# A change to a kernel

A Trainium2 kernel in raw Bass. Each change is traced through the code before it is run; then its result is given, and at the end why.

## The inputs

From the reference program:

~~~python
kernel_name = 'mk_gnn_resnorm_d2_gnn_r8_7613c3'
~~~

The reference program's inputs, by name, type and shape:

~~~text
x: float32 [12500, 32]
src: int32 [212500]
dst: int32 [212500]
edge_attr_32: float32 [212500, 32]
edge_type_86: int32 [212500]
L0_gnn_W1: float32 [96, 64]
L0_gnn_b1: float32 [64]
L0_gnn_W2: float32 [64, 32]
L0_gnn_b2: float32 [32]
L1_gnn_weight: float32 [16, 32, 32]
L1_gnn_w_comp: float32 [86, 16]
L1_gnn_self_loop_weight: float32 [32, 32]
L1_gnn_A1_w: float32 [32, 32]
L1_gnn_A1_b: float32 [32]
L1_gnn_A2_w: float32 [32, 32]
L1_gnn_A2_b: float32 [32]
L1_gnn_rel_emb: float32 [86, 32]
~~~

## The kernel

This version passes the check below. Parts that the changes do not touch are left out, as marked.

~~~python
from contextlib import ExitStack
import numpy as np
import concourse.bass as bass
from concourse import mybir
P = 128
N_NODES, N_EDGES = 12500, 212500
F = 32
HID = 64
BASES = 16
STREAMS = 4
LEN = 512
TILES = LEN // P
SLOTS = STREAMS * TILES
STEPS = -(-N_EDGES // (STREAMS * LEN))
STEPS += -STEPS % 8
STREAM = STEPS * LEN
EDGES = STREAMS * STREAM
ROW = EDGES // P
NODE_COLS = -(-N_NODES // P)
NODES = P * NODE_COLS
CHUNK = 14
CHUNKS = NODE_COLS // CHUNK
GROUPS = [(a, min(a + 4, CHUNK)) for a in range(0, CHUNK, 4)]
SHIFT = 16384
SEARCH = 11
SEARCHES = (NODE_COLS + 1) // SEARCH
EARLY_COLS = 5 * SEARCH - 1
HALVES = [(0, 1024), (1024, ROW)]
PARTS = 3
KCH = BASES // 4
BIG = 3.0e38
EPS = 1e-5
PRE = 8
C_BANK = [(2, 3, 6)[n % 3] for n in range(SLOTS - 1)] + [3]
C_FREE = [max(m for m in range(-SLOTS, n) if C_BANK[m % SLOTS] == C_BANK[n]) + 1 for n in range(SLOTS)]
G_BUFS = 8
IN_FLIGHT = 3
TURNS = ((5, 6, 8, 9), 11, 0)
LATE_TURNS = ((9, 11, 13, 14), 15, 2)
ZERO = 2 * ROW
N_ZERO = EDGES * F // (P * ZERO)
LATE = 2 * STREAMS * LEN + G_BUFS * LEN + 2 * STREAMS * LEN
LATE = max(LATE, ZERO + 3 * ROW + ROW + 1 + (NODE_COLS + 1) * P // 2)
fp32, bf16, i32 = mybir.dt.float32, mybir.dt.bfloat16, mybir.dt.int32
ALU = mybir.AluOpType
ACT = mybir.ActivationFunctionType
AX = mybir.AxisListType
def bc(ap, shape, axis):
    return ap.unsqueeze(axis).broadcast_to(shape)
class Step:
    def __init__(self, unroll, i, off):
        self.unroll, self.i, self.off = unroll, i, off
        self.known = isinstance(i, int)
        self.at = i * unroll + off
    def plus(self, n):
        return Step(self.unroll, self.i, self.off + n)
    def slot(self, n):
        return self.off % n
    def earlier(self, n):
        return self.i * (self.unroll // n) + self.off // n
    def exists(self):
        return not self.known or 0 <= self.at < STEPS
def run_steps(eng, body, unroll):
    for off in range(unroll):
        body(Step(unroll, 0, off))
    with eng.Fori(1, STEPS // unroll - 1) as i:
        for off in range(unroll):
            body(Step(unroll, i, off))
    for off in range(unroll):
        body(Step(unroll, STEPS // unroll - 1, off))
def build(nc, t):
    ctx = ExitStack()
    with ctx:
        def sb(name, shape, dt=fp32):
            return ctx.enter_context(nc.sbuf_tensor(name, shape, dt))
        def dram(name, shape, dt=fp32):
            return nc.dram_tensor(name, shape, dt, kind="Internal").ap()
        def sem(name):
            return ctx.enter_context(nc.semaphore(name))
        keep_dram = dram("keep_dram", [EDGES], bf16)
        type_dram = dram("type_dram", [EDGES], bf16)
        spread = dram("spread", [EDGES + NODES, F])
        max_rows = dram("max_rows", [EDGES, F])
        sum_rows = dram("sum_rows", [EDGES, 2 * F])
        h_dram = dram("h_dram", [NODES, 4 * F])
        y_dram = dram("y_dram", [NODES, F])
        ident = sb("ident", [P, P])
        w1 = sb("w1", [P, 3, 2, P])
        w2 = sb("w2", [P, 2, P])
        b1 = sb("b1", [P, 1])
        b2 = sb("b2", [P, F])
        a1w = sb("a1w", [P, F])
        a1b = sb("a1b", [P, 1])
# ... lines 94 to 109 left out
        early = sb("early", [P, 3 * NODE_COLS * F])
# ... lines 111 to 113 left out
        dst_i = early[:, 0:ROW].bitcast(i32)
        prev_i = early[:, ROW:2 * ROW].bitcast(i32)
        type_i = early[:, 2 * ROW:3 * ROW].bitcast(i32)
        keep_b = early[:, 3 * ROW:3 * ROW + ROW // 2].bitcast(bf16)
        type_b = early[:, 3 * ROW + ROW // 2:4 * ROW].bitcast(bf16)
        sel_f = early[:, 4 * ROW:4 * ROW + 2 * KCH * P].rearrange("p (k n) -> p k n", n=P)
        head = sb("head", [P, 1], i32)
        step_98 = sb("step_98", [P, P])
        minus_col = sb("minus_col", [P, NODE_COLS + 1])
        head_f = sb("head_f", [P, 1])
        head_col = sb("head_col", [P, NODE_COLS + 1])
        node_less = sb("node_less", [P, NODE_COLS + 1])
        rows_below = sb("rows_below", [P, NODE_COLS + 1])
# ... lines 127 to 143 left out
        node_c = sb("node_c", [P, CHUNK, F])
        stat_a = sb("stat_a", [P, CHUNK])
        stat_b = sb("stat_b", [P, CHUNK])
        stat_c = sb("stat_c", [P, CHUNK])
        last_rows = sb("last_rows", [P, 2, CHUNK, 2 * F])
        src_idx = sb("src_idx", [P, PRE, SLOTS], i32)
        xg = sb("xg", [P, 2, SLOTS, 4 * F])
        xg0 = xg[:, :, :, :].rearrange("p a k (b f) -> p (a k b f)", f=F).rearrange(
            "p (u k f) -> p u k f", u=PRE, f=F)
        ea = sb("ea", [P, 2, LEN])
        sp_in = sb("sp_in", [P, 2, SLOTS, F])
        keep = sb("keep", [P, 4, LEN], bf16)
        fresh = sb("fresh", [P, 2, LEN], bf16)
# ... lines 157 to 162 left out
        at = [0]
        def part(n):
            at[0] += n
            return late[:, at[0] - n:at[0]]
# ... lines 167 to 172 left out
        at[0] = 0
        zero = part(ZERO)
        lift = part(ROW)
        lift_parts = part(ROW + 1).bitcast(bf16).rearrange("p (c n) -> p c n", c=2)
        below = part((NODE_COLS + 1) * P // 2).bitcast(bf16).rearrange("p (t n) -> p t n", n=P)
        counted = part(ROW).bitcast(bf16).rearrange("p (u n) -> p u n", u=2)
        block_i = part(ROW).bitcast(i32)
        comp = sb("comp", [P, 2, 2, LEN], bf16)
        query, score, wmsg = (hid[:, k // 2, k % 2, :] for k in range(3))
        weight = xt
        node_t = hid[:, 1, 1, :]
        psum = ctx.enter_context(nc.psum_tensor("psum", [P, 8, 512], fp32))
        bank = [psum[:, i, :] for i in range(8)]
        loaded = sem("loaded")
        heads_in = sem("heads_in")
        search_in = sem("search_in")
        edges_in = sem("edges_in")
        filled = sem("filled")
        zeroed = sem("zeroed")
        parted = sem("parted")
# ... lines 193 to 204 left out
        dve_done = sem("dve_done")
# ... lines 206 to 227 left out
        gathered = [[sem(f"gathered{n}_{u}") for u in range((PRE, 2)[n])] for n in range(2)]
# ... lines 229 to 248 left out
        weight_ready = sem("weight_ready")
        coef_done = sem("coef_done")
        prod_ready = sem("prod_ready")
        msg_done = sem("msg_done")
        wmsg_ready = sem("wmsg_ready")
        src_copied = sem("src_copied")
        pool_issued = sem("pool_issued")
        waits_passed = {nc.sync: sem("sp_passed"), nc.gpsimd: sem("pool_passed")}
        N_CONST = 16
        N_SEARCH = 8
        block = ctx.enter_context(nc.Block())
        def wait_count(eng, s, semaphore, count):
            if s.known and count <= 0:
                return
            eng.wait_ge(semaphore, count)
            if not s.known and eng in waits_passed:
                eng.sem_inc(waits_passed[eng], 1)
        def wait_in(eng, s, semaphores, each=16):
            wait_count(eng, s, semaphores[s.slot(len(semaphores))], (s.earlier(len(semaphores)) + 1) * each)
        def wait_out(eng, s, semaphores, each=16):
            wait_count(eng, s, semaphores[s.slot(len(semaphores))], s.earlier(len(semaphores)) * each)
        def wait_step(eng, s, semaphore, each=1, lag=0, more=0):
            wait_count(eng, s, semaphore, (s.at - lag + 1) * each + more)
        found = [psum[:, 4 * u:4 * u + 4, :].rearrange("p b n -> p (b n)")[:, 0:ROW] for u in range(2)]
        rows_found = [psum[:, 4 * u + 3, 256:256 + NODE_COLS + 1] for u in range(2)]
        spread_v = spread[0:EDGES, :].rearrange("(s p k) f -> s p k f", s=STEPS, p=P)
        spread_heads = spread[0:STREAMS, :]
        max_v = max_rows.rearrange("(s p k) f -> s p k f", s=STEPS, p=P)
        sum_v = sum_rows.rearrange("(s p k) f -> s p k f", s=STEPS, p=P)
        keep_v = keep_dram.rearrange("(g s n) -> s g n", g=STREAMS, s=STEPS)
        type_v = type_dram.rearrange("(g s n) -> s g n", g=STREAMS, s=STEPS)
        ea_v = t["edge_t"].rearrange("p (s n) -> s p n", s=STEPS)
        idx_v = t["src_t"]
        h_nodes = h_dram.rearrange("(p t) (c f) -> p t c f", p=P, f=F)
        y_nodes = y_dram.rearrange("(p t) f -> p t f", p=P)
        full = N_NODES // NODE_COLS
        tail = N_NODES - full * NODE_COLS
        out_full = t["out"][0:full * NODE_COLS, :].rearrange("(p t) f -> p t f", p=full)
        out_tail = t["out"][full * NODE_COLS:, :].rearrange("(p t) f -> p t f", p=1)
        def border_rows(eng, table, n):
            ends = table[EDGES - STREAMS:EDGES, 0:F]
            eng.dma_start(border[:, :, :], ends.partition_broadcast(P)).then_inc(border_in[n], 16)
        @block.sync
        def _(sp):
            def index_load0(s):
                wait_out(sp, s, gathered[0], 16 * SLOTS)
                sp.dma_start(src_idx[:, s.slot(PRE), :], idx_v[s.at]).then_inc(idx_in[0][s.slot(PRE)], 16)
            for off in range(PRE):
                index_load0(Step(PRE, 0, off))
            sp.dma_start(heads4[:, :], t["heads4"]).then_inc(heads_in, 16)
            sp.dma_start(dst_i, t["dst_rows"]).then_inc(search_in, 16)
            sp.dma_start(block_i, t["block_rows"]).then_inc(search_in, 16)
            for tile, name in ((head, "head"), (step_98, "step_98"), (minus_col, "minus_col"),
                               (node_less, "node_less"), (node_half, "node_half"),
                               (spare_id, "spare_id")):
                sp.dma_start(tile[:, :], t[name]).then_inc(search_in, 16)
            sp.dma_start(prev_i, t["prev_rows"]).then_inc(edges_in, 16)
            sp.dma_start(type_i, t["type_rows"]).then_inc(edges_in, 16)
            for tile, name in ((row_id, "row_id"),
                               (ident, "ident"), (w1, "w1"), (w2, "w2"), (b1, "b1"), (a1w, "a1w"),
                               (a1b, "a1b"), (a2w, "a2w"), (self_w, "self_w"), (basis, "basis"),
                               (ones_blk, "ones_blk"), (sel_f, "sel"), (x, "x_nodes")):
                every = tuple(slice(None) for _ in tile.shape)
                sp.dma_start(tile[every], t[name]).then_inc(loaded, 16)
            sp.dma_start(b2[:, :], t["b2"].partition_broadcast(P)).then_inc(loaded, 16)
            sp.dma_start(a2b[:, :], t["a2b"].partition_broadcast(P)).then_inc(loaded, 16)
            sp.dma_start(rel[:, :], t["rel"]).then_inc(loaded, 16)
            sp.wait_ge(prepared, 2)
            sp.dma_start(keep_dram.rearrange("(p n) -> p n", p=P), keep_b).then_inc(prep_out, 16)
            sp.dma_start(type_dram.rearrange("(p n) -> p n", p=P), type_b).then_inc(prep_out, 16)
            sp.wait_ge(prep_out, 32)
            sp.wait_ge(ends_in, 16)
            sp.wait_ge(zeroed, 16 * N_ZERO)
            sp.dma_start(spread_heads, rows4[:, :]).then_inc(ends_out, 16)
            sp.wait_ge(x_spread, 16 * NODE_COLS)
            def keep_load(n, s):
                wait_step(sp, s, scanned[n], lag=4)
                for g in range(STREAMS):
                    sp.dma_start(keep[F * g:F * g + F, s.slot(4), :],
                                 keep_v[s.at][g].partition_broadcast(F)).then_inc(keep_in[n][s.slot(4)], 16)
            def loads0(s):
                index = s.plus(PRE - 2)
                if index.exists() and (not s.known or index.at >= PRE):
                    index_load0(index)
                wait_step(sp, s, s_turned[0], lag=2)
                sp.dma_start(sp_in[:, s.slot(2)], spread_v[s.at]).then_inc(spread_in[0][s.slot(2)], 16)
                wait_step(sp, s, hid_done, each=2, lag=2)
                sp.dma_start(ea[:, s.slot(2), :], ea_v[s.at]).then_inc(ea_in[s.slot(2)], 16)
                keep_load(0, s)
            run_steps(sp, loads0, PRE)
            for u in range(2):
                sp.wait_ge(stored[0][u], 16 * (STEPS // 2))
            border_rows(sp, max_rows, 0)
            for c in range(CHUNKS):
                cols = slice(c * CHUNK, (c + 1) * CHUNK)
                sp.wait_ge(node_ready, c + 1)
# ... lines 345 to 352 left out
            def loads1(s):
                wait_out(sp, s, gathered[1], 16 * SLOTS)
                sp.dma_start(src_idx[:, s.slot(2), :], idx_v[s.at]).then_inc(idx_in[1][s.slot(2)], 16)
                wait_step(sp, s, onehot_ready, lag=2)
                sp.dma_start(types[:, s.slot(2)], type_v[s.at].partition_broadcast(P)
                             ).then_inc(types_in[s.slot(2)], 16)
                wait_step(sp, s, s_turned[1], lag=2)
                sp.dma_start(sp_in[:, s.slot(2)], spread_v[s.at]).then_inc(spread_in[1][s.slot(2)], 16)
                keep_load(1, s)
            run_steps(sp, loads1, 4)
            for u in range(4):
                sp.wait_ge(stored[1][u], 16 * (STEPS // 4))
            border_rows(sp, sum_rows, 1)
            for c in range(CHUNKS):
# ... lines 367 to 375 left out
        def _(pool):
            calls = [0]
            def paced():
                if calls[0] >= IN_FLIGHT:
                    pool.wait_ge(pool_issued, calls[0] - IN_FLIGHT + 1)
                calls[0] += 1
            def gather(out, table, index, done):
                paced()
                pool.indirect_dma_start(out=out, out_offset=None, in_=table,
                                        in_offset=bass.IndirectOffsetOnAxis(ap=index, axis=0),
                                        engine_sem=pool_issued).then_inc(done, 16)
            def scatter(table, index, rows_, done):
                paced()
                pool.indirect_dma_start(out=table, out_offset=bass.IndirectOffsetOnAxis(ap=index, axis=0),
                                        in_=rows_, in_offset=None, engine_sem=pool_issued).then_inc(done, 16)
            def gathers0(s):
                wait_in(pool, s, idx_in[0])
                wait_step(pool, s, x_turned[0], lag=PRE)
                for k in range(SLOTS):
                    gather(xg0[:, s.slot(PRE), k, :], t["x_dram"], src_idx[:, s.slot(PRE), k:k + 1],
                           gathered[0][s.slot(PRE)])
            for off in range(PRE):
                gathers0(Step(PRE, 0, off))
            pool.wait_ge(heads_in, 16)
            gather(rows4[:, :], t["x_dram"], heads4[:, :], ends_in)
# ... lines 401 to 409 left out
            for u in range(2):
                pool.wait_ge(stored[0][u], 16 * (STEPS // 2))
            for c in range(CHUNKS):
                for k in range(c * CHUNK, (c + 1) * CHUNK):
# ... lines 414 to 421 left out
            def gathers1(s):
                wait_in(pool, s, idx_in[1])
                wait_step(pool, s, x_turned[1], each=STREAMS, lag=2)
                wait_step(pool, s, src_copied, lag=2)
                for k in range(SLOTS):
                    gather(xg[:, s.slot(2), k, :], h_dram, src_idx[:, s.slot(2), k:k + 1],
                           gathered[1][s.slot(2)])
            for n in range(STEPS):
                gathers1(Step(4, n // 4, n % 4))
            for u in range(4):
                pool.wait_ge(stored[1][u], 16 * (STEPS // 4))
            for c in range(CHUNKS):
                if c >= 2:
# ... lines 435 to 454 left out
            def store(n, s, tile, view):
                wait_step(act, s, o_ready[n])
                act.dma_start(view[s.at], tile).then_inc(stored[n][s.slot(len(stored[n]))], 16)
            def step0(s):
                u = s.slot(2)
                wait_step(act, s, x_turned[0])
                wait_step(act, s, hid_done, each=2, lag=2)
                act.copy(xt[:, u, :], bank[0][:, :]).then_inc(x_ready[0], 1)
                for q in range(2):
                    wait_step(act, s, hid_done, each=2, more=q - 1)
                    wait_step(act, s, v_done, lag=2)
                    act.activation(hid[:, u, q, :], bank[2 + q][:, :], ACT.Relu,
                                   bias=b1[:, 0:1]).then_inc(relu_done, 1)
                wait_step(act, s, o_turned[0])
                wait_out(act, s, stored[0])
                act.copy(out0[:, u].rearrange("p k f -> p (k f)"), bank[5][:, :]).then_inc(o_ready[0], 1)
                store(0, s, out0[:, u], max_v)
            run_steps(act, step0, PRE)
            def layer_norm(n):
                act.wait_ge(centred, n + 1)
                act.activation(node_c[:, :, :], node_b[:, :, :], ACT.Square).then_inc(squared, 1)
                act.wait_ge(var_ready, n + 1)
                act.activation(stat_b[:, :], stat_a[:, :], ACT.Sqrt, bias=eps[:, 0:1],
                               scale=1.0 / F).then_inc(dev_ready, 1)
# ... lines 479 to 490 left out
            def comp_copies(s):
                for q in range(2):
                    wait_step(act, s, comp_done)
                    wait_step(act, s, coef_done, each=SLOTS, lag=2)
                    act.copy(comp[:, s.slot(2), q, :], bank[q][:, :]).then_inc(comp_ready, 1)
            def x4_copy(s, g):
                wait_step(act, s, x_turned[1], each=STREAMS, more=g - 3)
                wait_step(act, s, prod_ready, each=SLOTS, lag=2)
                wait_step(act, s, key_done, lag=2)
                act.copy(x4[:, s.slot(2), g, :], bank[g % 2][:, :]).then_inc(x_ready[1], 1)
            def attend(s):
                wait_step(act, s, sum_done)
                wait_step(act, s, wmsg_ready, lag=2)
                act.activation(weight[:, s.slot(2), :], bank[1][:, :], ACT.Tanh, scale=float(F) ** -0.5
                               ).then_inc(weight_ready, 1)
            def src_copy(s):
                wait_in(act, s, gathered[1], 16 * SLOTS)
                wait_out(act, s, stored[1])
                act.copy(out1[:, s.slot(4), :, F:2 * F], xg[:, s.slot(2), :, 0:F]).then_inc(src_copied, 1)
            def finish(s):
                wait_step(act, s, o_turned[1])
                act.copy(out1[:, s.slot(4), :, 0:F], bank[4][:, :].rearrange("p (k f) -> p k f", f=F)
                         ).then_inc(o_ready[1], 1)
                wait_step(act, s, src_copied)
                store(1, s, out1[:, s.slot(4)], sum_v)
# ... lines 516 to 539 left out
        def _(dve):
            done = [0]
            def link(ins):
                done[0] += 1
                ins.then_inc(dve_done, 1)
                dve.wait_ge(dve_done, done[0])
# ... lines 546 to 551 left out
            dve.tensor_tensor(lift_parts[:, 1, 0:ROW], lift, lift_parts[:, 0, 0:ROW], ALU.subtract
                              ).then_inc(lifted, 1)
            dve.memset(lift_parts[:, 0, ROW:ROW + 1], 1.0).then_inc(lifted, 1)
            link(dve.tensor_copy(head_f[:, :], head[:, :]))
            link(dve.tensor_scalar(head_col[:, :], minus_col[:, :], head_f[:, 0:1], None, ALU.add))
            def count(k):
                for q, (a, b) in enumerate(HALVES):
                    dve.wait_ge(fetched[0], 2 * (k // 2) + q + 1)
                    if k > 0:
                        dve.wait_ge(dve_counted, 2 * (k // 2) + q - 1)
                    dve.tensor_scalar(counted[:, 0, a:b], found[0][:, a:b], node_less[:, k:k + 1], None,
                                      ALU.is_lt, ALU.add, accum_out=inside[:, q, k:k + 1]
                                      ).then_inc(dve_counted, 1)
            def table_row(edge, out, a, b):
                link(dve.tensor_scalar(out, edge, float(STREAMS), None, ALU.mult))
                for g in range(1, STREAMS):
                    link(dve.tensor_scalar(past[:, a:b], edge, float(g * STREAM), float(1 - EDGES), ALU.is_ge,
                                           ALU.mult))
                    link(dve.tensor_tensor(out, out, past[:, a:b], ALU.add))
            def place_nodes(a, b):
# ... lines 572 to 582 left out
                link(dve.tensor_scalar(inside[:, 0, odd], inside[:, 0, odd], 0.5, 0.5 * ROW, ALU.mult, ALU.add))
                dve.wait_ge(rows_read, 2 if a == 0 else 4)
                link(dve.scalar_tensor_tensor(first[:, new], rows_below[:, new], float(ROW), inside[:, 0, new],
                                              ALU.mult, ALU.add))
                begin, end = first[:, a:b], first[:, a + 1:b + 1]
                row, spare = place[:, a:b], spare_id[:, a:b]
                link(dve.tensor_tensor(has[:, a:b], end, begin, ALU.is_gt))
                table_row(begin, row, a, b)
                link(dve.tensor_tensor(row, row, spare, ALU.subtract))
                link(dve.tensor_tensor(row, row, has[:, a:b], ALU.mult))
                link(dve.tensor_tensor(row, row, spare, ALU.add))
                dve.tensor_copy(place_i[:, a:b], row).then_inc(placed, 1)
            next_count = 0
            for c in range(SEARCHES):
                cols = slice(c * SEARCH, (c + 1) * SEARCH)
                dve.tensor_tensor(below[:, cols, :], bc(step_98[:, :], [P, SEARCH, P], 1),
                                  bc(head_col[:, cols], [P, SEARCH, P], 2), ALU.is_gt).then_inc(below_ready, 1)
                if c == 1:
                    dve.wait_ge(edges_in, 32)
                    dve.tensor_tensor(keep_b, dst_i, prev_i, ALU.is_equal).then_inc(prepared, 1)
                    dve.tensor_copy(type_b, type_i).then_inc(prepared, 1)
                while next_count < c * SEARCH:
                    count(next_count)
                    next_count += 2
                if c * SEARCH == EARLY_COLS + 1:
                    place_nodes(0, EARLY_COLS)
            while next_count < NODE_COLS + 1:
                count(next_count)
# ... lines 611 to 631 left out
            dve.tensor_copy(sel[:, :, :], sel_f[:, :, :]).then_inc(parted, 1)
            def before(s, tile, start=0.0):
                u = s.slot(2)
                return start if s.known and s.at == 0 else tile[:, 1 - u, LEN - 1:LEN]
            def spread_scan(n, s, b):
                wait_in(dve, s, keep_in[n], 16 * STREAMS)
                wait_step(dve, s, s_turned[n])
                wait_step(dve, s, d_ready[n], lag=1)
                dve.tensor_tensor_scan(dt_[:, s.slot(2), :], keep[:, s.slot(4), :], bank[b][:, :],
                                       before(s, dt_), ALU.mult, ALU.add).then_inc(d_ready[n], 1)
            def step0(s):
                u = s.slot(2)
                wait_step(dve, s, hid_done, each=2, lag=2)
                spread_scan(0, s, 1)
                wait_step(dve, s, scanned[0], lag=2)
                dve.tensor_scalar(fresh[:, u, :], keep[:, s.slot(4), :], -1.0, BIG, ALU.add, ALU.mult
                                  ).then_inc(fresh_ready, 1)
                wait_step(dve, s, v_done)
                wait_step(dve, s, fresh_ready)
                wait_step(dve, s, o_turned[0], lag=2)
                wait_step(dve, s, scanned[0], lag=1)
                dve.tensor_tensor_scan(scan[:, u, :], fresh[:, u, :], bank[4][:, :], before(s, scan, -BIG),
                                       ALU.add, ALU.max).then_inc(scanned[0], 1)
            run_steps(dve, step0, PRE)
            shape = [P, CHUNK, F]
            def layer_norm(n, out):
                link(dve.tensor_reduce(stat_a[:, :], node_a[:, :, :], AX.X, ALU.add))
                link(dve.tensor_scalar(stat_c[:, :], stat_a[:, :], 1.0 / F, None, ALU.mult))
                dve.tensor_tensor(node_b[:, :, :], node_a[:, :, :], bc(stat_c[:, :], shape, 2), ALU.subtract
                                  ).then_inc(centred, 1)
                dve.wait_ge(centred, n + 1)
                dve.wait_ge(squared, n + 1)
                dve.tensor_reduce(stat_a[:, :], node_c[:, :, :], AX.X, ALU.add).then_inc(var_ready, 1)
                dve.wait_ge(dev_ready, n + 1)
                link(dve.reciprocal(stat_c[:, :], stat_b[:, :]))
                dve.tensor_tensor(out, node_b[:, :, :], bc(stat_c[:, :], shape, 2), ALU.mult
                                  ).then_inc(node_ready, 1)
                dve.wait_ge(node_ready, n + 1)
            dve.wait_ge(border_in[0], 16)
            for c in range(CHUNKS):
# ... lines 672 to 684 left out
                dve.tensor_tensor(y[:, cols, :], bank[7][:, 0:CHUNK * F].rearrange("p (t f) -> p t f", f=F),
                                  bc(a2b[:, :], shape, 1), ALU.add).then_inc(y_ready, 1)
            def one_hot(s):
                wait_in(dve, s, types_in)
                wait_step(dve, s, rel_done, lag=2)
                dve.tensor_scalar(onehot[:, s.slot(2), :, :], types[:, s.slot(2), :, :], row_id[:, 0:1], None,
                                  ALU.is_equal).then_inc(onehot_ready, 1)
            def find_query(s):
                wait_step(dve, s, d_ready[1])
                wait_step(dve, s, rel_done)
                wait_step(dve, s, score_ready, lag=1)
                dve.tensor_tensor(query, dt_[:, s.slot(2), :], bank[5][:, :], ALU.add).then_inc(query_ready, 1)
            def find_score(s):
                wait_step(dve, s, query_ready)
                wait_step(dve, s, key_done)
                wait_step(dve, s, sum_done, lag=1)
                dve.scalar_tensor_tensor(score, bank[0][:, :], a1b[:, 0:1], query, ALU.add, ALU.mult
                                         ).then_inc(score_ready, 1)
# ... lines 703 to 709 left out
            def weigh(s):
                wait_step(dve, s, msg_done, each=KCH)
                wait_step(dve, s, weight_ready)
                wait_step(dve, s, scanned[1], lag=1)
                dve.scalar_tensor_tensor(wmsg, weight[:, s.slot(2), :], 0.0, bank[7][:, :], ALU.max, ALU.mult
                                         ).then_inc(wmsg_ready, 1)
            def sum_scan(s):
                wait_step(dve, s, wmsg_ready)
                wait_step(dve, s, o_turned[1], lag=2)
                dve.tensor_tensor_scan(scan[:, s.slot(2), :], keep[:, s.slot(4), :], wmsg, before(s, scan),
                                       ALU.mult, ALU.add).then_inc(scanned[1], 1)
# ... lines 721 to 745 left out
            for c in range(CHUNKS):
# ... lines 747 to 755 left out
                dve.tensor_tensor(node_a[:, :, :], v, bank[7][:, 0:CHUNK * F].rearrange("p (t f) -> p t f", f=F),
                                  ALU.add).then_inc(added, 1)
                dve.wait_ge(added, c + 1)
                link(dve.tensor_tensor(node_b[:, :, :], node_a[:, :, :], bc(has[:, cols], shape, 2), ALU.mult))
# ... lines 760 to 763 left out
        def _(pe):
            pe.wait_ge(lifted, 2)
            for k in range(NODE_COLS + 1):
# ... lines 767 to 771 left out
                for q, half in enumerate(HALVES):
# ... lines 773 to 779 left out
                    if q == 1:
                        last_ = pe.matmul(rows_found[u][:, k:k + 1], below[:, k, :],
                                          lift_parts[:, 0, ROW:ROW + 1], start=True, stop=True)
                    last_.then_inc(fetched[u], 1)
            pe.wait_ge(loaded, 16 * N_CONST)
            pe.wait_ge(parted, 1)
            def spread_turn(n, s, b):
                wait_in(pe, s, spread_in[n])
                out = bank[b][:, :].rearrange("p (n j) -> p j n", j=TILES)
                for j in range(TILES):
                    last_ = pe.transpose(out[:, j, :], sp_in[:, s.slot(2), j * STREAMS:(j + 1) * STREAMS, :],
                                         ident[:, :])
                last_.then_inc(s_turned[n], 1)
            def scan_turn(n, s, b):
                wait_step(pe, s, scanned[n])
                wait_step(pe, s, o_ready[n], lag=1)
                src = scan[:, s.slot(2), :].rearrange("p (n j) -> p j n", j=TILES)
                for j in range(TILES):
                    last_ = pe.transpose(bank[b][:, P * j:P * j + P], src[:, j, :], ident[:, :])
                last_.then_inc(o_turned[n], 1)
            def step0(s):
                u = s.slot(2)
                wait_in(pe, s, gathered[0], 16 * SLOTS)
                wait_step(pe, s, x_ready[0], lag=1)
                out = bank[0][:, :].rearrange("p (n j) -> p j n", j=TILES)
                for j in range(TILES):
                    last_ = pe.transpose(out[:, j, :], xg0[:, s.slot(PRE), j * STREAMS:(j + 1) * STREAMS, :],
                                         ident[:, :])
                last_.then_inc(x_turned[0], 1)
                wait_step(pe, s, d_ready[0], lag=1)
                spread_turn(0, s, 1)
                wait_step(pe, s, x_ready[0])
                wait_in(pe, s, ea_in)
                for q in range(2):
                    wait_step(pe, s, relu_done, each=2, lag=1, more=q - 1)
                    for k, rhs in enumerate((xt, ea, dt_)):
                        if rhs is dt_:
                            wait_step(pe, s, d_ready[0])
                        last_ = pe.matmul(bank[2 + q][:, :], w1[:, (0, 2, 1)[k], q, :], rhs[:, u, :],
                                          start=k == 0, stop=k == 2)
                    last_.then_inc(hid_done, 1)
                wait_step(pe, s, scanned[0], lag=1)
                for q in range(2):
                    wait_step(pe, s, relu_done, each=2, more=q - 1)
                    last_ = pe.matmul(bank[4][:, :], w2[:, q, :], hid[:, u, q, :], start=q == 0, stop=q == 1)
                last_.then_inc(v_done, 1)
                scan_turn(0, s, 5)
            run_steps(pe, step0, PRE)
            def node_map(n, source, weights):
                if n > 0:
                    pe.wait_ge(turned_sb, n)
                for k, (a, b) in enumerate(GROUPS):
                    m = F * (b - a)
                    last_ = pe.transpose(bank[6][0:m, P * k:P * k + P], source[:, a:b, :], ident[:, :])
                last_.then_inc(turned, 1)
                pe.wait_ge(turned_sb, n + 1)
                for k, (a, b) in enumerate(GROUPS):
                    m = F * (b - a)
                    last_ = pe.matmul(bank[7][:, F * a:F * b], node_t[0:m, P * k:P * k + P],
                                      weights[0:m, 0:m], start=True, stop=True)
                last_.then_inc(mapped, 1)
            for c in range(CHUNKS):
                pe.wait_ge(node_ready, c + 1)
# ... lines 843 to 845 left out
            def coef(s, n):
                k, g = divmod(n, STREAMS)
                wait_step(pe, s, prod_ready, each=SLOTS, lag=1, more=C_FREE[n])
                pe.matmul(bank[C_BANK[n]][:, :], sel[:, (g % 2) * KCH + k, :], comp[:, s.slot(2), g // 2, :],
                          start=True, stop=True).then_inc(coef_done, 1)
            def messages(s, k):
                wait_step(pe, s, prod_ready, each=SLOTS, more=(k + 1) * STREAMS - SLOTS)
                if k == 0:
                    wait_step(pe, s, wmsg_ready, lag=1)
                for g in range(STREAMS):
                    last_ = pe.matmul(bank[7][F * g:F * g + F, :], basis[:, k, :],
                                      prod[:, (k * STREAMS + g) % G_BUFS, :], start=k == 0, stop=k == KCH - 1,
                                      tile_position=(0, F * g))
                last_.then_inc(msg_done, 1)
            def score_sum(s):
                wait_step(pe, s, score_ready)
                pe.matmul(bank[1][:, :], ones_blk[:, :], score, start=True, stop=True).then_inc(sum_done, 1)
            def compose(s):
# ... lines 864 to 866 left out
                for g in range(STREAMS):
                    o = 64 * (g % 2)
                    last_ = pe.matmul(bank[g // 2][o:o + 64, :], comp_lhs[:, :], onehot[:, s.slot(2), g, :],
                                      start=True, stop=True, tile_position=(0, o))
                last_.then_inc(comp_done, 1)
            def relate(s):
                wait_step(pe, s, onehot_ready)
# ... lines 874 to 891 left out
            def find_key(s):
                wait_step(pe, s, x_ready[1], each=STREAMS)
                for g in range(STREAMS):
                    last_ = pe.matmul(bank[0][F * g:F * g + F, :], a1w[:, :], x4[:, s.slot(2), g, :],
                                      start=True, stop=True, tile_position=(0, F * g))
                last_.then_inc(key_done, 1)
# ... lines 898 to 937 left out
def _blocks(a, n):
    r, c = a.shape
    out = np.zeros((n * r, n * c), a.dtype)
    for i in range(n):
        out[i * r:(i + 1) * r, i * c:(i + 1) * c] = a
    return out
def kernel(x, src, dst, edge_attr_32, edge_type_86, L0_gnn_W1, L0_gnn_b1, L0_gnn_W2, L0_gnn_b2,
# ... lines 945 to 951 left out
    x_pad = np.concatenate([xs, np.zeros((NODES - N_NODES, F), f32)])
    src_pad = np.concatenate([src, np.zeros(pad, src.dtype)])
    dst_pad = np.concatenate([dst, np.full(pad, NODES, dst.dtype)])
    type_pad = np.concatenate([types, np.zeros(pad, types.dtype)])
    attr_pad = np.concatenate([attr, np.zeros((pad, F), f32)])
    prev = np.concatenate([np.full(1, -1, dst.dtype), dst_pad[:-1]])
    W1 = np.asarray(L0_gnn_W1).reshape(3, F, HID)
    w1 = np.zeros((P, 3, 2, P), f32)
    w2 = np.zeros((P, 2, P), f32)
    for g in range(STREAMS):
        q, o = g // 2, HID * (g % 2)
        w1[F * g:F * g + F, :, q, o:o + HID] = W1.transpose(1, 0, 2)
        w2[o:o + HID, q, F * g:F * g + F] = np.asarray(L0_gnn_W2)
# ... lines 965 to 972 left out
    rel[:n_types, :F] = np.asarray(L1_gnn_rel_emb)
    rel[:n_types, F:] = np.asarray(L1_gnn_w_comp)
    nodes = (np.arange(P)[:, None] * NODE_COLS + np.arange(NODE_COLS + 1)[None, :]).astype(f32)
    arrays = {
        "x_dram": x_pad,
        "x_nodes": x_pad.reshape(P, NODE_COLS, F),
        "src_t": src_pad.reshape(STREAMS, STEPS, P, TILES).transpose(1, 2, 3, 0).reshape(STEPS, P, SLOTS),
        "dst_rows": dst_pad.reshape(P, ROW),
        "prev_rows": prev.reshape(P, ROW),
        "type_rows": type_pad.reshape(P, ROW),
        "block_rows": np.concatenate([np.full(ROW, SHIFT, dst.dtype), dst_pad[:-ROW]]).reshape(P, ROW),
        "head": dst_pad[::ROW].reshape(P, 1),
        "step_98": np.tile(nodes[:, 0], (P, 1)),
        "minus_col": np.tile(-np.arange(NODE_COLS + 1, dtype=f32), (P, 1)),
        "heads4": dst_pad[::STREAM].reshape(STREAMS, 1),
        "edge_t": attr_pad.reshape(STREAMS, STREAM, F).transpose(0, 2, 1).reshape(P, STREAM),
        "w1": w1,
        "w2": w2,
        "b1": np.tile(np.asarray(L0_gnn_b1), 2).reshape(P, 1),
        "b2": np.asarray(L0_gnn_b2),
        "a1w": np.concatenate([np.asarray(L1_gnn_A1_w).T, np.zeros((P - F, F), f32)]),
        "a1b": np.tile(np.asarray(L1_gnn_A1_b), 4).reshape(P, 1),
# ... lines 995 to 1009 left out
    t = {k: nc.dram_tensor("in_" + k, a.shape, mybir.dt.from_np(a.dtype), kind="ExternalInput").ap()
         for k, a in arrays.items()}
    t["out"] = nc.dram_tensor("out", (N_NODES, F), fp32, kind="ExternalOutput").ap()
# ... lines 1013 to 1016 left out
~~~

## The check

Each version is built for the chip and then run in the instruction-level simulator with its race detector on. The run must end, and the outputs must be finite and agree with the reference within bounds. A version can fail by a data race, a semaphore race, a deadlock, NaN or inf, wrong values, a read of memory that it has not written, or a refusal by the build. The simulator fills memory that was never written with NaN and refuses most reads of bytes that still belong to an earlier tile.

## Change 1, to the kernel above

~~~diff
--- before.py
+++ after.py
@@ -31,6 +31,12 @@
 BIG = 3.0e38
 EPS = 1e-5
 PRE = 8
+HOT = 2
+COLD = SLOTS - HOT
+FIRST_HOT = 6
+PICK = 14
+CLASSES = NODES // (PICK * P)
+HOT_COLS = STEPS * HOT
 C_BANK = [(2, 3, 6)[n % 3] for n in range(SLOTS - 1)] + [3]
 C_FREE = [max(m for m in range(-SLOTS, n) if C_BANK[m % SLOTS] == C_BANK[n]) + 1 for n in range(SLOTS)]
 G_BUFS = 8
@@ -84,6 +90,7 @@
         sum_rows = dram("sum_rows", [EDGES, 2 * F])
         h_dram = dram("h_dram", [NODES, 4 * F])
         y_dram = dram("y_dram", [NODES, F])
+        class_dram = dram("class_dram", [STEPS * HOT * P])
         ident = sb("ident", [P, P])
         w1 = sb("w1", [P, 3, 2, P])
         w2 = sb("w2", [P, 2, P])
@@ -117,6 +124,10 @@
         keep_b = early[:, 3 * ROW:3 * ROW + ROW // 2].bitcast(bf16)
         type_b = early[:, 3 * ROW + ROW // 2:4 * ROW].bitcast(bf16)
         sel_f = early[:, 4 * ROW:4 * ROW + 2 * KCH * P].rearrange("p (k n) -> p k n", n=P)
+        hot_at = 4 * ROW + 2 * KCH * P
+        hot_i, hot_f, div_i, div_f = (early[:, hot_at + 2 * HOT_COLS * k:hot_at + 2 * HOT_COLS * (k + 1)]
+                                      for k in range(4))
+        hot_i, div_i, over = hot_i.bitcast(i32), div_i.bitcast(i32), hot_i
         head = sb("head", [P, 1], i32)
         step_98 = sb("step_98", [P, P])
         minus_col = sb("minus_col", [P, NODE_COLS + 1])
@@ -147,6 +158,10 @@
         stat_c = sb("stat_c", [P, CHUNK])
         last_rows = sb("last_rows", [P, 2, CHUNK, 2 * F])
         src_idx = sb("src_idx", [P, PRE, SLOTS], i32)
+        class_id = sb("class_id", [P, CLASSES])
+        lane_id = sb("lane_id", [P, PICK])
+        lane = sb("lane", [P, HOT_COLS])
+        lane_hot = sb("lane_hot", [P, HOT, PICK])
         xg = sb("xg", [P, 2, SLOTS, 4 * F])
         xg0 = xg[:, :, :, :].rearrange("p a k (b f) -> p (a k b f)", f=F).rearrange(
             "p (u k f) -> p u k f", u=PRE, f=F)
@@ -177,12 +192,21 @@
         below = part((NODE_COLS + 1) * P // 2).bitcast(bf16).rearrange("p (t n) -> p t n", n=P)
         counted = part(ROW).bitcast(bf16).rearrange("p (u n) -> p u n", u=2)
         block_i = part(ROW).bitcast(i32)
+        at[0] = 0
+        x_hot = part(ZERO)[:, 0:NODE_COLS * F].rearrange("p (c n) -> p c n", c=CLASSES)
+        x_parts = part(PARTS * NODE_COLS * F // 2).bitcast(bf16).rearrange("p (c q n) -> p c q n", c=CLASSES, q=PARTS)
+        x_rest = part(2 * PICK * F).rearrange("p (k n) -> p k n", k=2)
+        class_in = part(2 * HOT * P).rearrange("p (u n) -> p u n", u=2)
+        class_hot = part(CLASSES * HOT * P).bitcast(bf16).rearrange("p (u c n) -> p u c n", u=2, c=CLASSES)
+        picks = part(HOT * PICK * F).rearrange("p (t h f) -> p t h f", t=HOT, h=PICK)
         comp = sb("comp", [P, 2, 2, LEN], bf16)
         query, score, wmsg = (hid[:, k // 2, k % 2, :] for k in range(3))
         weight = xt
         node_t = hid[:, 1, 1, :]
         psum = ctx.enter_context(nc.psum_tensor("psum", [P, 8, 512], fp32))
         bank = [psum[:, i, :] for i in range(8)]
+        hot_bank = psum[:, 8 - HOT:8, 0:PICK * F].rearrange("p t (h f) -> p t h f", f=F)
+        lane_v = lane[:, :].rearrange("p (s t) -> p s t", t=HOT)
         loaded = sem("loaded")
         heads_in = sem("heads_in")
         search_in = sem("search_in")
@@ -252,6 +276,16 @@
         msg_done = sem("msg_done")
         wmsg_ready = sem("wmsg_ready")
         src_copied = sem("src_copied")
+        hot_in = sem("hot_in")
+        class_ready = sem("class_ready")
+        class_out = sem("class_out")
+        x_hot_in = sem("x_hot_in")
+        parts_ready = sem("parts_ready")
+        classes_in = [sem(f"classes_in{u}") for u in range(2)]
+        hot_built = sem("hot_built")
+        hot_done = sem("hot_done")
+        hot_read = sem("hot_read")
+        hot_ready = sem("hot_ready")
         pool_issued = sem("pool_issued")
         waits_passed = {nc.sync: sem("sp_passed"), nc.gpsimd: sem("pool_passed")}
         N_CONST = 16
@@ -265,6 +299,11 @@
                 eng.sem_inc(waits_passed[eng], 1)
         def wait_in(eng, s, semaphores, each=16):
             wait_count(eng, s, semaphores[s.slot(len(semaphores))], (s.earlier(len(semaphores)) + 1) * each)
+        def gathered0(s, use):
+            whole = 16 * HOT if s.slot(PRE) < FIRST_HOT else 0
+            return (s.earlier(PRE) + use) * 16 * COLD + whole
+        def hot(s):
+            return not s.known or FIRST_HOT <= s.at < STEPS
         def wait_out(eng, s, semaphores, each=16):
             wait_count(eng, s, semaphores[s.slot(len(semaphores))], s.earlier(len(semaphores)) * each)
         def wait_step(eng, s, semaphore, each=1, lag=0, more=0):
@@ -279,6 +318,7 @@
         type_v = type_dram.rearrange("(g s n) -> s g n", g=STREAMS, s=STEPS)
         ea_v = t["edge_t"].rearrange("p (s n) -> s p n", s=STEPS)
         idx_v = t["src_t"]
+        class_v = class_dram.rearrange("(s n) -> s n", s=STEPS)
         h_nodes = h_dram.rearrange("(p t) (c f) -> p t c f", p=P, f=F)
         y_nodes = y_dram.rearrange("(p t) f -> p t f", p=P)
         full = N_NODES // NODE_COLS
@@ -291,7 +331,8 @@
         @block.sync
         def _(sp):
             def index_load0(s):
-                wait_out(sp, s, gathered[0], 16 * SLOTS)
+                if not s.known or s.at >= PRE:
+                    wait_count(sp, s, gathered[0][s.slot(PRE)], gathered0(s, 0))
                 sp.dma_start(src_idx[:, s.slot(PRE), :], idx_v[s.at]).then_inc(idx_in[0][s.slot(PRE)], 16)
             for off in range(PRE):
                 index_load0(Step(PRE, 0, off))
@@ -302,6 +343,10 @@
                                (node_less, "node_less"), (node_half, "node_half"),
                                (spare_id, "spare_id")):
                 sp.dma_start(tile[:, :], t[name]).then_inc(search_in, 16)
+            sp.dma_start(hot_i[:, 0:HOT_COLS], t["hot_rows"]).then_inc(hot_in, 16)
+            sp.dma_start(hot_i[:, HOT_COLS:], t["hot_cols"]).then_inc(hot_in, 16)
+            sp.dma_start(class_id[:, :], t["class_id"]).then_inc(hot_in, 16)
+            sp.dma_start(lane_id[:, :], t["lane_id"]).then_inc(hot_in, 16)
             sp.dma_start(prev_i, t["prev_rows"]).then_inc(edges_in, 16)
             sp.dma_start(type_i, t["type_rows"]).then_inc(edges_in, 16)
             for tile, name in ((row_id, "row_id"),
@@ -320,7 +365,15 @@
             sp.wait_ge(ends_in, 16)
             sp.wait_ge(zeroed, 16 * N_ZERO)
             sp.dma_start(spread_heads, rows4[:, :]).then_inc(ends_out, 16)
+            sp.dma_start(x_hot, t["x_hot"]).then_inc(x_hot_in, 16)
+            sp.wait_ge(class_ready, 1)
+            sp.dma_start(class_dram.rearrange("(p n) -> p n", p=P), div_f[:, 0:HOT_COLS]).then_inc(class_out, 16)
+            sp.wait_ge(class_out, 16)
             sp.wait_ge(x_spread, 16 * NODE_COLS)
+            def class_load(s):
+                wait_step(sp, s, hot_built, lag=2, more=-FIRST_HOT)
+                sp.dma_start(class_in[:, s.slot(2), :], class_v[s.at].partition_broadcast(P)
+                             ).then_inc(classes_in[s.slot(2)], 16)
             def keep_load(n, s):
                 wait_step(sp, s, scanned[n], lag=4)
                 for g in range(STREAMS):
@@ -335,6 +388,8 @@
                 wait_step(sp, s, hid_done, each=2, lag=2)
                 sp.dma_start(ea[:, s.slot(2), :], ea_v[s.at]).then_inc(ea_in[s.slot(2)], 16)
                 keep_load(0, s)
+                if hot(s.plus(4)):
+                    class_load(s.plus(4))
             run_steps(sp, loads0, PRE)
             for u in range(2):
                 sp.wait_ge(stored[0][u], 16 * (STEPS // 2))
@@ -391,7 +446,7 @@
             def gathers0(s):
                 wait_in(pool, s, idx_in[0])
                 wait_step(pool, s, x_turned[0], lag=PRE)
-                for k in range(SLOTS):
+                for k in range(COLD if s.at >= FIRST_HOT else SLOTS):
                     gather(xg0[:, s.slot(PRE), k, :], t["x_dram"], src_idx[:, s.slot(PRE), k:k + 1],
                            gathered[0][s.slot(PRE)])
             for off in range(PRE):
@@ -592,6 +647,16 @@
                 link(dve.tensor_tensor(row, row, has[:, a:b], ALU.mult))
                 link(dve.tensor_tensor(row, row, spare, ALU.add))
                 dve.tensor_copy(place_i[:, a:b], row).then_inc(placed, 1)
+            def find_classes():
+                dve.wait_ge(hot_in, 64)
+                link(dve.tensor_copy(hot_f, hot_i))
+                link(dve.tensor_scalar(div_i, hot_f, 0.5, 1.0 / PICK, ALU.add, ALU.mult))
+                link(dve.tensor_copy(div_f, div_i))
+                link(dve.tensor_scalar(div_f, div_f, float(PICK), None, ALU.mult))
+                link(dve.tensor_tensor(over, div_f, hot_f, ALU.is_gt))
+                link(dve.scalar_tensor_tensor(div_f, over, -float(PICK), div_f, ALU.mult, ALU.add))
+                dve.tensor_tensor(lane[:, :], hot_f[:, HOT_COLS:], div_f[:, HOT_COLS:], ALU.subtract
+                                  ).then_inc(class_ready, 1)
             next_count = 0
             for c in range(SEARCHES):
                 cols = slice(c * SEARCH, (c + 1) * SEARCH)
@@ -601,6 +666,8 @@
                     dve.wait_ge(edges_in, 32)
                     dve.tensor_tensor(keep_b, dst_i, prev_i, ALU.is_equal).then_inc(prepared, 1)
                     dve.tensor_copy(type_b, type_i).then_inc(prepared, 1)
+                if c == 2:
+                    find_classes()
                 while next_count < c * SEARCH:
                     count(next_count)
                     next_count += 2
@@ -639,6 +706,29 @@
                 wait_step(dve, s, d_ready[n], lag=1)
                 dve.tensor_tensor_scan(dt_[:, s.slot(2), :], keep[:, s.slot(4), :], bank[b][:, :],
                                        before(s, dt_), ALU.mult, ALU.add).then_inc(d_ready[n], 1)
+            def split(c):
+                link(dve.tensor_copy(x_parts[:, c, 0, :], x_hot[:, c, :]))
+                link(dve.tensor_tensor(x_rest[:, 0, :], x_hot[:, c, :], x_parts[:, c, 0, :], ALU.subtract))
+                link(dve.tensor_copy(x_parts[:, c, 1, :], x_rest[:, 0, :]))
+                link(dve.tensor_tensor(x_rest[:, 1, :], x_rest[:, 0, :], x_parts[:, c, 1, :], ALU.subtract))
+                dve.tensor_copy(x_parts[:, c, 2, :], x_rest[:, 1, :]).then_inc(parts_ready, 1)
+            def build_hot(s):
+                u = s.slot(2)
+                wait_count(dve, s, classes_in[u], (s.earlier(2) - FIRST_HOT // 2 + 1) * 16)
+                wait_step(dve, s, hot_done, each=HOT, lag=2, more=-HOT * FIRST_HOT)
+                size = [P, CLASSES, HOT * P]
+                dve.tensor_tensor(class_hot[:, u, :, :], bc(class_in[:, u, :], size, 1),
+                                  bc(class_id[:, :], size, 2), ALU.is_equal).then_inc(hot_built, 1)
+            def pick_hot(s, lanes):
+                size = [P, HOT, PICK, F]
+                link(dve.tensor_tensor(lane_hot[:, :, :], bc(lane_id[:, :], size[:3], 1), bc(lanes, size[:3], 2),
+                                       ALU.is_equal))
+                wait_step(dve, s, hot_done, each=HOT, more=-HOT * FIRST_HOT)
+                wait_step(dve, s, hot_ready, lag=1, more=-FIRST_HOT)
+                dve.tensor_tensor(picks, hot_bank, bc(lane_hot[:, :, :], size, 3), ALU.mult).then_inc(hot_read, 1)
+                wait_step(dve, s, hot_read, more=-FIRST_HOT)
+                dve.tensor_reduce(xg0[:, s.slot(PRE), COLD:SLOTS, :], picks.rearrange("p t h f -> p t f h"), AX.X,
+                                  ALU.add).then_inc(hot_ready, 1)
             def step0(s):
                 u = s.slot(2)
                 wait_step(dve, s, hid_done, each=2, lag=2)
@@ -646,12 +736,22 @@
                 wait_step(dve, s, scanned[0], lag=2)
                 dve.tensor_scalar(fresh[:, u, :], keep[:, s.slot(4), :], -1.0, BIG, ALU.add, ALU.mult
                                   ).then_inc(fresh_ready, 1)
+                if s.known and 2 * s.at < CLASSES + 1:
+                    if s.at == 0:
+                        dve.wait_ge(x_hot_in, 16)
+                    for c in range(2 * s.at, min(2 * s.at + 2, CLASSES)):
+                        split(c)
+                if hot(s.plus(3)):
+                    build_hot(s.plus(3))
                 wait_step(dve, s, v_done)
                 wait_step(dve, s, fresh_ready)
                 wait_step(dve, s, o_turned[0], lag=2)
                 wait_step(dve, s, scanned[0], lag=1)
                 dve.tensor_tensor_scan(scan[:, u, :], fresh[:, u, :], bank[4][:, :], before(s, scan, -BIG),
                                        ALU.add, ALU.max).then_inc(scanned[0], 1)
+                if hot(s.plus(2)):
+                    n = s.plus(2)
+                    pick_hot(n, lane_v[:, n.at, :])
             run_steps(dve, step0, PRE)
             shape = [P, CHUNK, F]
             def layer_norm(n, out):
@@ -797,9 +897,25 @@
                 for j in range(TILES):
                     last_ = pe.transpose(bank[b][:, P * j:P * j + P], src[:, j, :], ident[:, :])
                 last_.then_inc(o_turned[n], 1)
+            def hot_tiles(s, a, b):
+                for n in range(a, b):
+                    tile, c = divmod(n, CLASSES)
+                    if c == 0:
+                        wait_step(pe, s, hot_read, lag=1, more=-FIRST_HOT)
+                        if tile == 0:
+                            wait_step(pe, s, hot_built, more=-FIRST_HOT)
+                            pe.wait_ge(parts_ready, CLASSES)
+                    for q in range(PARTS):
+                        last_ = pe.matmul(bank[8 - HOT + tile][:, 0:PICK * F],
+                                          class_hot[:, s.slot(2), c, P * tile:P * tile + P], x_parts[:, c, q, :],
+                                          start=c == 0 and q == 0, stop=c == CLASSES - 1 and q == PARTS - 1)
+                    if c == CLASSES - 1:
+                        last_.then_inc(hot_done, 1)
             def step0(s):
                 u = s.slot(2)
-                wait_in(pe, s, gathered[0], 16 * SLOTS)
+                wait_count(pe, s, gathered[0][s.slot(PRE)], gathered0(s, 1))
+                if hot(s):
+                    wait_step(pe, s, hot_ready, more=-FIRST_HOT)
                 wait_step(pe, s, x_ready[0], lag=1)
                 out = bank[0][:, :].rearrange("p (n j) -> p j n", j=TILES)
                 for j in range(TILES):
@@ -808,6 +924,8 @@
                 last_.then_inc(x_turned[0], 1)
                 wait_step(pe, s, d_ready[0], lag=1)
                 spread_turn(0, s, 1)
+                if hot(s.plus(2)):
+                    hot_tiles(s.plus(2), 0, 5)
                 wait_step(pe, s, x_ready[0])
                 wait_in(pe, s, ea_in)
                 for q in range(2):
@@ -818,11 +936,15 @@
                         last_ = pe.matmul(bank[2 + q][:, :], w1[:, (0, 2, 1)[k], q, :], rhs[:, u, :],
                                           start=k == 0, stop=k == 2)
                     last_.then_inc(hid_done, 1)
+                if hot(s.plus(2)):
+                    hot_tiles(s.plus(2), 5, 8)
                 wait_step(pe, s, scanned[0], lag=1)
                 for q in range(2):
                     wait_step(pe, s, relu_done, each=2, more=q - 1)
                     last_ = pe.matmul(bank[4][:, :], w2[:, q, :], hid[:, u, q, :], start=q == 0, stop=q == 1)
                 last_.then_inc(v_done, 1)
+                if hot(s.plus(2)):
+                    hot_tiles(s.plus(2), 8, HOT * CLASSES)
                 scan_turn(0, s, 5)
             run_steps(pe, step0, PRE)
             def node_map(n, source, weights):
@@ -955,6 +1077,7 @@
     type_pad = np.concatenate([types, np.zeros(pad, types.dtype)])
     attr_pad = np.concatenate([attr, np.zeros((pad, F), f32)])
     prev = np.concatenate([np.full(1, -1, dst.dtype), dst_pad[:-1]])
+    src_t = src_pad.reshape(STREAMS, STEPS, P, TILES).transpose(1, 2, 3, 0).reshape(STEPS, P, SLOTS)
     W1 = np.asarray(L0_gnn_W1).reshape(3, F, HID)
     w1 = np.zeros((P, 3, 2, P), f32)
     w2 = np.zeros((P, 2, P), f32)
@@ -976,7 +1099,7 @@
     arrays = {
         "x_dram": x_pad,
         "x_nodes": x_pad.reshape(P, NODE_COLS, F),
-        "src_t": src_pad.reshape(STREAMS, STEPS, P, TILES).transpose(1, 2, 3, 0).reshape(STEPS, P, SLOTS),
+        "src_t": src_t,
         "dst_rows": dst_pad.reshape(P, ROW),
         "prev_rows": prev.reshape(P, ROW),
         "type_rows": type_pad.reshape(P, ROW),
@@ -984,6 +1107,11 @@
         "head": dst_pad[::ROW].reshape(P, 1),
         "step_98": np.tile(nodes[:, 0], (P, 1)),
         "minus_col": np.tile(-np.arange(NODE_COLS + 1, dtype=f32), (P, 1)),
+        "hot_rows": src_t[:, :, COLD:].transpose(0, 2, 1).reshape(P, HOT_COLS),
+        "hot_cols": src_t[:, :, COLD:].transpose(1, 0, 2).reshape(P, HOT_COLS),
+        "class_id": PICK * (P * np.arange(CLASSES, dtype=f32)[None, :] + np.arange(P, dtype=f32)[:, None]),
+        "lane_id": np.tile(np.arange(PICK, dtype=f32), (P, 1)),
+        "x_hot": x_pad.reshape(CLASSES, P, PICK * F).transpose(1, 0, 2),
         "heads4": dst_pad[::STREAM].reshape(STREAMS, 1),
         "edge_t": attr_pad.reshape(STREAMS, STREAM, F).transpose(0, 2, 1).reshape(P, STREAM),
         "w1": w1,
~~~

### Trace

1. Hunks in the diff's order.
 - Constants HOT=2, COLD=14, FIRST_HOT=6, PICK=14, CLASSES, HOT_COLS.
 - DRAM `class_dram`; four views at the end of `early`; SBUF tiles `class_id`, `lane_id`, `lane`, `lane_hot`.
 - Third overlay of `late`: `x_hot`, `x_parts`, `x_rest`, `class_in`, `class_hot`, `picks`; `hot_bank` on banks 6 and 7; `lane_v`.
 - Eleven semaphores; helpers `gathered0` and `hot`; `class_v`.
 - SP: new counts in `index_load0`, four loads, `x_hot` load, `class_dram` store, `class_load`.
 - Pool: 14 gathers from step 6 on.
 - DVE: `find_classes`, `split`, `build_hot`, `pick_hot`, and calls in `step0`.
 - PE: `hot_tiles` in three pieces, new waits in `step0`.
 - Host: five new arrays.

2. Sizes. STEPS is 104, ROW 1664, NODE_COLS 98, NODES 12544, CLASSES 12544/1792 = 7, HOT_COLS 208. `early` has 9408 columns; `hot_at` = 6656 + 1024 = 7680, and four views of 416 end at 9344. The `late` overlay takes 3328 + 4704 + 896 + 512 + 1792 + 896 = 12128 columns, against LATE = 16321. Both fit.

3. Do the overlays hit live bytes? `x_hot` lies on `zero`; its load follows `sp.wait_ge(zeroed, 16 * N_ZERO)`. `x_parts` lies on `lift`, `lift_parts` and `below`; DVE writes it in `step0`, after the searches. `class_in` is filled after `sp.wait_ge(x_spread, 16 * NODE_COLS)`, which follows placement. The search readers are finished by then on the printed chain; part of `place_nodes` is not printed.

4. Class arithmetic. (n + 0.5)/14 is converted to int; whether conversion truncates or rounds, `over` takes 14 off where 14q > n. So `div_f` is 14·floor(n/14), and `lane` is n minus that. `hot_rows` flattens as (step, tile, partition), which is `class_v`'s row of 256; `hot_cols` gives `lane_v` as (step, tile). `class_id` is 14(128c + p), matching `x_hot` from `reshape(CLASSES, P, PICK * F)`. The values are right. `over` reuses `hot_i` only after the linked copy to `hot_f`.

5. `gathered0`. Slots 0 to 5 get 256 on first use and 224 after that; slots 6 and 7 get 224 always. With e earlier uses, the wait is (e+1)·224 + 32 for slots 0 to 5, which equals 256 + 224e. At step 8, slot 0: 480 for PE and 256 for the index reload. The counts agree. The rest of the pool's step loop is not printed; `paced` keeps a Python count.

6. `class_load` and `build_hot`. Loading step 6 needs at−7 = −1, so nothing; step 8 needs `hot_built` ≥ 1. `classes_in` for step 6 is (3−3+1)·16 = 16, for step 8 it is 32. For `class_load` the peels cover targets 6..11 and 100..103, the loop 12..99. `hot_done` at step 8 waits 2, step 6's two tiles. Each `class_hot` buffer is thus rewritten only after its matmuls.

7. Banks 6 and 7. Printed `step0` matmuls use banks 0 to 5. `hot_tiles(s)` waits `hot_read` ≥ at−6, so step 7 waits for step 6's read. DVE reads `hot_bank` after `hot_done` reaches 2(at−5), both tiles. No collision there. Each tile's chain starts at c=0, q=0 in its own bank, with 448 fp32 columns inside 512. `picks` has one PSUM input, which the Trainium skill's limit of one PSUM tensor input per VectorE instruction permits.

8. Is there a cycle? PE step s needs `hot_ready` for s, from the end of DVE step s−2, which needs `hot_done` for s, finished in PE step s−2 before `scan_turn`. `hot_tiles(s)` in PE step s−2 needs `hot_built` for s, from DVE step s−3. SP's `class_load(s+4)` needs the build for s+2 from DVE step s−1. Every dependency points backwards. `split` does classes 0-1, 2-3, 4-5, 6 in steps 0 to 3, so `parts_ready` reaches 7 before PE's step 4 needs it.

9. Ordering inside `pick_hot`. The first instruction is wrapped: `link(dve.tensor_tensor(lane_hot[:, :, :], ...))`, and `picks` then reads `lane_hot`. `link` is
 `done[0] += 1`, `ins.then_inc(dve_done, 1)`, `dve.wait_ge(dve_done, done[0])`.
 The wait value is a Python number fixed when the code is traced. Does it remain right inside `with eng.Fori(1, STEPS // unroll - 1) as i`?
 `run_steps` emits that body once with eight offsets, and it runs for i = 1 to 11. `pick_hot` is called for all eight, since `hot` returns true when `s` is not known.

10. By hand: let D be `dve_done` when the loop is entered. The earlier links match, as everything before, including the first peel, runs once. In trip i=1, the eight links wait D+1 to D+8, each met only by its own increment. At the start of trip i=2 the semaphore is D+8. The first `lane_hot` write will raise it to D+9, but its wait is still ≥ D+1, already met. The same holds for all eight links and for trips 3 to 11. By the end the semaphore is D+88 while Python counted D+8.

11. Does another wait close that read-after-write? Between the `lane_hot` write and `picks` stand `wait_step(dve, s, hot_done, ...)`, satisfied by PE matmuls that do not depend on this `lane_hot` write, and `wait_step(dve, s, hot_ready, lag=1, ...)`, the previous pick's reduce. Neither follows from this write. The two are adjacent DVE compute instructions over the same bytes. The Trainium skill's VectorE page says the pipeline drain does not make a same-engine read-after-write safe. So from trip 2 on (step 16, picking for step 18), `picks` reads `lane_hot` with nothing ordering it.

12. The debt also outlives the loop: the last peel's links and `layer_norm`'s, such as `link(dve.tensor_reduce(stat_a...))` before a read of `stat_a`, wait values up to 80 too low. These are further unordered reads, later in time.

13. The neighbouring accesses: `picks` to the reduce is guarded by `hot_read` with a loop-relative count, and the reduce to PE by `hot_ready`. `lane` itself is ordered through SP's `class_ready` wait and later DMA loads that DVE waits on. Only the Python-counted link breaks.

14. Weighing. Placement, values, banks and progress hold on the printed lines. The stale `dve_done` wait is certain on every schedule from the second trip of the loop, and comes before the later stale links. Since the wait passes too early rather than never, it does not hang. The forecast is a data race on `lane_hot`, between its comparison write and the multiply that reads it; stale lanes giving wrong rows would be only a consequence.

Verdict before the run: it fails with a data race (chance of passing: 4 in 100).

### Result

The version failed with a data race.

~~~text
RaceCondition: Single-core race (core 0)
READ(lane_hot) without proper synchronization with prior op WRITE(lane_hot) which is DVE instruction #329, but this READ is only synchronized with DVE instructions through #326.
Prior Instruction I-17776 : DVE TensorTensor out=[dt.float32@lane_hot_set:[[28, 128], [1, 28]]] in=[dt.float32@lane_id_set:[[14, 128], [0, 2], [1, 14]], dt.float32@lane_set:R[DVE_tmp_17779][[208, 128], [1, 2], [0, 14]]] op=AluOpType.is_equal  update:S[dve_done]++1
Current Instruction I-17792 : DVE TensorTensor wait:S[hot_ready]>=R[DVE_tmp_17789] out=[dt.float32@late_set+11232:[[16321, 128], [1, 896]]] in=[dt.float32@psum_set+3072:[[4096, 128], [512, 2], [1, 448]], dt.float32@lane_hot_set:[[28, 128], [1, 28], [0, 32]]] op=AluOpType.mult  update:S[hot_read]++1
~~~

## Trying a fix

Steps 9 to 11 found this: the message's WRITE(lane_hot), DVE instruction #329, is I-17776, and its `dve_done` wait is stale inside the loop; I-17792 is the multiply. The write needs its own semaphore and a count that follows the step. That also removes step 12's debt.

~~~diff
--- before.py
+++ after.py
@@ -287,4 +287,5 @@
         hot_read = sem("hot_read")
         hot_ready = sem("hot_ready")
+        lane_ready = sem("lane_ready")
         pool_issued = sem("pool_issued")
         waits_passed = {nc.sync: sem("sp_passed"), nc.gpsimd: sem("pool_passed")}
@@ -722,6 +723,7 @@
             def pick_hot(s, lanes):
                 size = [P, HOT, PICK, F]
-                link(dve.tensor_tensor(lane_hot[:, :, :], bc(lane_id[:, :], size[:3], 1), bc(lanes, size[:3], 2),
-                                       ALU.is_equal))
+                dve.tensor_tensor(lane_hot[:, :, :], bc(lane_id[:, :], size[:3], 1), bc(lanes, size[:3], 2),
+                                  ALU.is_equal).then_inc(lane_ready, 1)
+                wait_step(dve, s, lane_ready, more=-FIRST_HOT)
                 wait_step(dve, s, hot_done, each=HOT, more=-HOT * FIRST_HOT)
                 wait_step(dve, s, hot_ready, lag=1, more=-FIRST_HOT)
~~~

The first pick, for step 6, waits for 1, and the pick for step 18 waits for 13, which only its own comparison supplies. The count holds through both peels and the loop, and later links match `dve_done` again. The comparison that each wait needs precedes it on DVE, so no cycle arises. The remaining risks are one more semaphore and a fault in the unprinted pool loop that the early stop hid; both look small. Chance of passing: 88 in 100.

The patched version passed the check.

The pass confirms that the `lane_hot` read is now ordered and that nothing hidden behind the race fails the check; the patched version was not run on a chip. The patch cures the fault: its count moves with the step. It gives up no overlap the change intended, since `link` already placed a wait there, and costs one semaphore. The printed lines show no other `link` inside a hardware loop.

## Why change 1 failed

The deciding rule has two parts. A constant wait in a loop emitted once, on a semaphore that keeps rising, orders only the first trip; that follows from the code. The VectorE page of the Trainium skill adds that the drain does not make a same-engine read-after-write safe, so back-to-back the 28 values may be read stale on a chip. Before the change, the printed `link` calls stood outside the hardware loops, so each emitted wait ran once.

The trace in hindsight. The forecast was right, and steps 9 to 11 decided it. The recount holds: 104/8 = 13, so 11 trips of 8 links give D+88 against a count of D+8, a lag of 80. Step 3 admits that part of `place_nodes` is unprinted, and step 5 the same for the pool's step loop; the patched version leaves those parts untouched and passes, which settles both for the simulator. Step 12's later stale links were not reached by the failing run; the patched version lacks them, because the call in the loop no longer uses `link`.

To carry over. When a helper that counts in Python is called inside a hardware loop emitted once, check that its wait value moves with the trip. If it does not and the semaphore keeps rising, look for another wait that orders the dependent instruction, on whichever engine it runs, after the producer.
